# Reordering the last output-projection tiles, the final attend and the matching Pool and Vector work at the end of the attention phase

A Trainium2 kernel in raw Bass, reviewed for correctness before it was run.

## The reference

~~~python
import numpy as np
import jax
import jax.numpy as jnp
def _softmax(x, axis=-1):
    return jax.nn.softmax(x, axis=axis)
def _gelu(x):
    return jax.nn.gelu(x, approximate=True)
def _silu(x):
    return jax.nn.silu(x)
def _sigmoid(x):
    return jax.nn.sigmoid(x)
def _layernorm(x, axis=-1, eps=1e-05):
    m = jnp.mean(x, axis=axis, keepdims=True)
    v = jnp.var(x, axis=axis, keepdims=True)
    return (x - m) / jnp.sqrt(v + eps)
def _scatter_add(tgt, idx, src, axis=0):
    return tgt.at[idx].add(src)
def _segment_sum(src, seg, n):
    return jax.ops.segment_sum(src, seg, n)
kernel_name = 'mk_sandwich_d1_jaxref_r8_c21502'
def setup_inputs(seed: int=0):
    np.random.seed(seed)
    _w = jnp.asarray
    def _L0_attn_setup():
        import jax, jax.numpy as jnp
        import numpy as np
        Q_DIM = 512
        N_HEADS = 32
        HEAD_DIM = 128
        INNER = N_HEADS * HEAD_DIM
        EPS = 1e-06
        def rms_norm(x, w):
            xf = x.astype(jnp.float32)
            var = jnp.mean(xf * xf, axis=-1, keepdims=True)
            return (w.astype(jnp.float32) * xf * jax.lax.rsqrt(var + EPS)).astype(x.dtype)
        key = jax.random.key(seed)
        ks = jax.random.split(key, 12)
        s = 1.0 / np.sqrt(Q_DIM)
        return {'hidden_states': jax.random.normal(ks[0], (2, 256, Q_DIM), dtype=jnp.float32), 'Wq': jax.random.normal(ks[1], (Q_DIM, INNER), dtype=jnp.float32) * s, 'bq': jnp.zeros((INNER,), dtype=jnp.float32), 'Wk': jax.random.normal(ks[2], (Q_DIM, INNER), dtype=jnp.float32) * s, 'bk': jnp.zeros((INNER,), dtype=jnp.float32), 'Wv': jax.random.normal(ks[3], (Q_DIM, INNER), dtype=jnp.float32) * s, 'bv': jnp.zeros((INNER,), dtype=jnp.float32), 'Wo': jax.random.normal(ks[4], (INNER, Q_DIM), dtype=jnp.float32) * s, 'bo': jnp.zeros((Q_DIM,), dtype=jnp.float32), 'gq': jnp.ones((INNER,), dtype=jnp.float32), 'gk': jnp.ones((INNER,), dtype=jnp.float32)}
    _L0_attn_in = _L0_attn_setup()
    def _L0_ffn_setup():
        import jax, jax.numpy as jnp
        import numpy as np
        MAX_THRESHOLD = 1.0 / 8.0
        SCALING = 32.0 / 16.0
        key = jax.random.key(seed)
        ks = jax.random.split(key, 8)
        B_, S, D, O, E, R = (4, 256, 512, 512, 8, 16)
        sd = 1.0 / np.sqrt(D)
        return {'x': jax.random.normal(ks[0], (B_, S, D), jnp.float32), 'W_base': jax.random.normal(ks[1], (O, D), jnp.float32) * sd, 'b_base': jax.random.normal(ks[2], (O,), jnp.float32) * 0.01, 'W_gate': jax.random.normal(ks[3], (E, D), jnp.float32) * sd, 'W_thr': jax.random.normal(ks[4], (1, D), jnp.float32) * sd, 'b_thr': jax.random.normal(ks[5], (1,), jnp.float32) * 0.01, 'A': jax.random.normal(ks[6], (E, R, D), jnp.float32) * sd, 'B': jax.random.normal(ks[7], (O,), jnp.float32)[None, :, None] * jnp.zeros((E, O, R), jnp.float32) + jax.random.normal(jax.random.fold_in(key, 7), (E, O, R), jnp.float32) * (1.0 / np.sqrt(R))}
    _L0_ffn_in = _L0_ffn_setup()
    _d = {'L0_attn_hidden_states': _L0_attn_in['hidden_states'], 'L0_attn_Wq': _L0_attn_in['Wq'], 'L0_attn_bq': _L0_attn_in['bq'], 'L0_attn_Wk': _L0_attn_in['Wk'], 'L0_attn_bk': _L0_attn_in['bk'], 'L0_attn_Wv': _L0_attn_in['Wv'], 'L0_attn_bv': _L0_attn_in['bv'], 'L0_attn_Wo': _L0_attn_in['Wo'], 'L0_attn_bo': _L0_attn_in['bo'], 'L0_attn_gq': _L0_attn_in['gq'], 'L0_attn_gk': _L0_attn_in['gk'], 'L0_ffn_W_base': _L0_ffn_in['W_base'], 'L0_ffn_b_base': _L0_ffn_in['b_base'], 'L0_ffn_W_gate': _L0_ffn_in['W_gate'], 'L0_ffn_W_thr': _L0_ffn_in['W_thr'], 'L0_ffn_b_thr': _L0_ffn_in['b_thr'], 'L0_ffn_A': _L0_ffn_in['A'], 'L0_ffn_B': _L0_ffn_in['B']}
    _x0 = _d['L0_attn_hidden_states']
    _d['L0_attn_hidden_states'] = jax.random.normal(jax.random.fold_in(jax.random.key(seed), 1), (2, 512, 512), dtype=_x0.dtype)
    del _x0
    return _d
def reference(L0_attn_hidden_states, L0_attn_Wq, L0_attn_bq, L0_attn_Wk, L0_attn_bk, L0_attn_Wv, L0_attn_bv, L0_attn_Wo, L0_attn_bo, L0_attn_gq, L0_attn_gk, L0_ffn_W_base, L0_ffn_b_base, L0_ffn_W_gate, L0_ffn_W_thr, L0_ffn_b_thr, L0_ffn_A, L0_ffn_B):
    def _L0_attn_ref(hidden_states, Wq, bq, Wk, bk, Wv, bv, Wo, bo, gq, gk):
        import jax, jax.numpy as jnp
        import numpy as np
        Q_DIM = 512
        N_HEADS = 32
        HEAD_DIM = 128
        INNER = N_HEADS * HEAD_DIM
        EPS = 1e-06
        def rms_norm(x, w):
            xf = x.astype(jnp.float32)
            var = jnp.mean(xf * xf, axis=-1, keepdims=True)
            return (w.astype(jnp.float32) * xf * jax.lax.rsqrt(var + EPS)).astype(x.dtype)
        B, S, _ = hidden_states.shape
        q = hidden_states @ Wq + bq
        k = hidden_states @ Wk + bk
        v = hidden_states @ Wv + bv
        q = rms_norm(q, gq)
        k = rms_norm(k, gk)
        q = q.reshape(B, S, N_HEADS, HEAD_DIM).transpose(0, 2, 1, 3)
        k = k.reshape(B, S, N_HEADS, HEAD_DIM).transpose(0, 2, 1, 3)
        v = v.reshape(B, S, N_HEADS, HEAD_DIM).transpose(0, 2, 1, 3)
        scale = 1.0 / np.sqrt(HEAD_DIM)
        attn = jnp.einsum('bhqd,bhkd->bhqk', q.astype(jnp.float32), k.astype(jnp.float32)) * scale
        attn = jax.nn.softmax(attn, axis=-1)
        out = jnp.einsum('bhqk,bhkd->bhqd', attn, v.astype(jnp.float32))
        out = out.transpose(0, 2, 1, 3).reshape(B, S, INNER).astype(hidden_states.dtype)
        return out @ Wo + bo
    def _L0_ffn_ref(x, W_base, b_base, W_gate, W_thr, b_thr, A, B):
        import jax, jax.numpy as jnp
        import numpy as np
        MAX_THRESHOLD = 1.0 / 8.0
        SCALING = 32.0 / 16.0
        base = jnp.einsum('bsd,od->bso', x, W_base) + b_base
        D = x.shape[-1]
        xf = x.reshape(-1, D)
        gate_logits = jax.nn.softmax(xf @ W_gate.T, axis=-1)
        thresholds = jax.nn.sigmoid(xf @ W_thr.T + b_thr) * MAX_THRESHOLD
        adapted = gate_logits - thresholds
        selected = (adapted >= 0).astype(x.dtype)
        weights = adapted * selected
        wsum = jnp.sum(weights, axis=-1, keepdims=True)
        wsum = jnp.where(wsum == 0, jnp.ones_like(wsum), wsum)
        weights = weights / wsum
        h = jnp.einsum('nd,erd->ner', xf, A)
        moe = jnp.einsum('ner,ne,eor->no', h, weights, B) * SCALING
        out = base + moe.reshape(base.shape)
        return out
    x = L0_attn_hidden_states
    x = x + _layernorm(_L0_attn_ref(_layernorm(x, axis=-1), L0_attn_Wq, L0_attn_bq, L0_attn_Wk, L0_attn_bk, L0_attn_Wv, L0_attn_bv, L0_attn_Wo, L0_attn_bo, L0_attn_gq, L0_attn_gk), axis=-1)
    x = x + _layernorm(_L0_ffn_ref(_layernorm(x, axis=-1), L0_ffn_W_base, L0_ffn_b_base, L0_ffn_W_gate, L0_ffn_W_thr, L0_ffn_b_thr, L0_ffn_A, L0_ffn_B), axis=-1)
    return x
_drawn_inputs = setup_inputs
def setup_inputs(seed=0):
    import zlib
    import numpy as np
    out = dict(_drawn_inputs(seed))
    spreads = {'L0_attn_bq': (0.0, 0.1),
     'L0_attn_bk': (0.0, 0.8),
     'L0_attn_bv': (0.0, 0.1),
     'L0_attn_bo': (0.0, 0.1),
     'L0_attn_gq': (1.0, 0.2),
     'L0_attn_gk': (1.0, 0.2)}
    factors = {'L0_ffn_b_base': 8.0}
    for name, (base, spread) in spreads.items():
        noise = np.random.default_rng([zlib.crc32(name.encode()), seed]).standard_normal(out[name].shape)
        drawn = base * np.exp(spread * noise) if base else spread * noise
        out[name] = jnp.asarray(drawn.astype(out[name].dtype))
    for name, factor in factors.items():
        out[name] = (out[name] * factor).astype(out[name].dtype)
    return out
~~~

## The kernel before

This version passed the check below.

Parts that the change does not touch are left out, as marked.

~~~python
from contextlib import ExitStack
import concourse.bass as bass
from concourse import mybir
F32 = mybir.dt.float32
F32R = mybir.dt.float32r
F16 = mybir.dt.float16
ALU = mybir.AluOpType
ACT = mybir.ActivationFunctionType
AX = mybir.AxisListType
P = 128
def build(nc, x, w_qk, w_vo, tables, bo, w_base, w_in, b_t, b_base, b_thr, out):
    NT = x.shape[0]
    D = x.shape[2]
    C = D // P
    HEADS = w_qk.shape[0]
    INNER = HEADS * P
    PAIRS = HEADS // 2
    TB = NT // 2
    S = TB * P
    TOK = NT * P
    E = 8
    R = P // E
    IN = P + E + 1
    WIDE = 2 * P
    LN_EPS, RMS_EPS = 1e-5, 1e-6
    SCORE_SCALE = float(P) ** -0.5
    assert C == TB == 4 and S == 512
    BY_BATCH = [(par, g) for b in range(2) for par in range(2) for g in (2 * b, 2 * b + 1)]
    vo_top_scratch = nc.dram_tensor("vo_top_scratch", [2, P], F32, kind="Internal").ap()
    qk_top_scratch = nc.dram_tensor("qk_top_scratch", [HEADS, P, 2], F32, kind="Internal").ap()
    q_k_scratch = nc.dram_tensor("q_k_scratch", [HEADS, 2, P, 2, S], F32, kind="Internal").ap()
    with ExitStack() as ctx:
        def sb(name, shape, dt=F32, stack=ctx):
            return stack.enter_context(nc.sbuf_tensor(name, shape, dt))
        def sem(name):
            return ctx.enter_context(nc.semaphore(name))
        ps = ctx.enter_context(nc.psum_tensor("ps", [P, 8, 512], F32))
        SCORE, YB, VB, OB = 0, 4, 6, 7
        X_UP, W_UP, QK_UP, P_UP = 2.0 ** 10, 2.0 ** 14, 2.0 ** 9, 2.0 ** 14
        V_DOWN = 2.0 ** 15 / (D * W_UP * X_UP)
        Q_DOWN = 2.0 ** 14 / (D * W_UP * X_UP)
        O_DOWN = 0.5 / P_UP
        B_UP = W_UP * X_UP * V_DOWN * 0.5 / W_UP
        LEAST = 1e-20
        X = (0, 1, 2, 3, 2, 3, 6, 7)
        SUMS = (5, 5, 7, 1)
        Z = ((4, 5, 6, 7), (7, 6, 7, 6))
        HIDDEN = (2, 2)
        BASE = ((0, 1, 4, 5), (7, 6, 0, 1))
        HW = (6, 4)
# ... lines 51 to 287 left out
        def _(sp):
# ... lines 289 to 316 left out
            def store_qk(h, par, b, count):
# ... lines 318 to 320 left out
                sp.dma_start(q_k_scratch[bass.ds(h, 1), b].rearrange("a p w n -> p (a w) n"),
                             qk_out[:, par, b]).then_inc(stored[par][b], 16)
            def phase_a(i, o, weights=True, tops=True, top=True, unit=3, more=None):
                h, par = 4 * i + o, o % 2
                if tops:
# ... lines 326 to 396 left out
            def load_wo(p):
                sp.wait_ge(wo_lo_ready, 2 * p + 2)
                sp.dma_start(wo_stage[:, :, :], w_vo[bass.ds(p + PAIRS + 1, 1)].rearrange(
                    "a p (h n) -> p (a h) n", h=2)).then_inc(wo_loaded, 16)
            def step(p, s, first=False, weights=True, more=True):
                n = 4 * p + s
                if more:
# ... lines 404 to 411 left out
                if not (first and s < 2):
                    sp.wait_ge(o_product, n - 1)
                    sp.sem_inc(turn_begun, 1)
                sp.dma_start_transpose(pair_k[:, s % 2, 0].rearrange("p i k q -> p (i k) q"),
                                       pair_q[:, 0].rearrange("p i k -> p (i k)")).then_inc(high_turned, 16)
                sp.wait_ge(low_ready, 4 * n + 4)
                sp.sem_inc(turn_begun, 1)
                sp.dma_start_transpose(pair_k[:, s % 2, 1].rearrange("p i k q -> p (i k) q"),
                                       pair_q[:, 1].rearrange("p i k -> p (i k)")).then_inc(low_turned, 16)
            for s in range(4):
                step(0, s, first=True)
# ... lines 423 to 462 left out
        def _(pool):
# ... lines 464 to 544 left out
            ADDED = 4 * HEADS + 4
# ... lines 546 to 560 left out
            def split_o(s, n):
# ... lines 562 to 567 left out
                pool.tensor_tensor(otl[:, sl, cols], o_t[:, sl, :], oth[:, sl, cols],
                                   ALU.subtract).then_inc(otl_ready, 1)
            def step(p, s, par, prepare=True, weights=True):
                n = 4 * p + s
                split_o((s - 2) % 4, n - 2)
                if prepare:
                    scale_k(p + s // 2, (s + 2) % 4)
                if weights:
                    if s == 0:
                        split_wo(p, par, 1, n - 2)
                    if s == 1:
                        split_wv(p + 1, 1 - par, 0, n - 2)
                    if s == 2:
                        split_wv(p + 1, 1 - par, 2, n - 2)
                    if s == 3:
                        split_wo(p + 1, 1 - par, 0, n - 2)
                if prepare:
                    low_k((s + 2) % 4, n + 2)
            split_o(0, 0)
            pool.wait_ge(rms_row_ready, 2)
            scale_k(0, 3)
            last_low_q(2)
            low_k(3, 3)
            scale_k(1, 0)
            split_o(1, 1)
            low_k(0, 4)
            scale_k(1, 1)
            split_wo(1, 1, 0, 1)
            low_k(1, 5)
            last_low_q(3)
            step(1, 0, 1)
            for s in range(1, 4):
                step(1, s, 1)
            with pool.Fori(1, PAIRS // 2 - 1) as i:
                for s in range(4):
                    step(2 * i, s, 0)
                for s in range(4):
                    step(2 * i + 1, s, 1)
            for s in range(4):
                step(PAIRS - 2, s, 0)
            step(PAIRS - 1, 0, 1)
            step(PAIRS - 1, 1, 1, weights=False)
            def low_base(c):
                pool.wait_ge(ffn_hi_ready, c + 1)
                pool.tensor_tensor(wb_lo[:, c, :], wb_stage[:, c, :], f32(wb_hi)[:, c, :],
                                   ALU.subtract).then_inc(ffn_lo_ready, 1)
            low_base(0)
            low_base(1)
            step(PAIRS - 1, 2, 1, prepare=False, weights=False)
            low_base(2)
            low_base(3)
            pool.wait_ge(ffn_hi_ready, C + 1)
            pool.tensor_tensor(bt_lo[:, :], bt_stage, f32(bt_hi[:, :]), ALU.subtract).then_inc(ffn_lo_ready, 1)
            step(PAIRS - 1, 3, 1, prepare=False, weights=False)
            pool.wait_ge(ffn_hi_ready, C + 2)
            pool.tensor_tensor(in_lo, in_stage, f32(in_hi), ALU.subtract).then_inc(ffn_lo_ready, 1)
            split_o(2, 4 * PAIRS - 2)
            def add_ffn(t):
                pool.wait_ge(y_shifted, t + 1)
                pool.wait_ge(ffn_normed, t + 1)
                pool.tensor_tensor(y[:, t, :], y[:, t, :], x_again(t), ALU.add).then_inc(out_ready[0], 1)
            ln_roots(1, 0, TB)
            ln_roots(2, 0, TB)
            ln_roots(1, TB, TB)
            ln_roots(2, TB, TB)
            ln_roots(3, 0, TB)
            pool.wait_ge(out_ready[1], 1)
            add_ffn(0)
            add_ffn(2)
            add_ffn(3)
            for t in range(TB, NT - 1):
                ln_roots(3, t, 1)
            add_ffn(TB)
            add_ffn(TB + 1)
            ln_roots(3, NT - 1, 1)
        @block.scalar
        def _(act):
            def high_wa(h, slot):
                act.wait_ge(qk_up_ready, h + 1)
                for w in range(2):
                    act.activation(wa_hi[:, slot, w], wa_stage[:, slot, w], ACT.Copy,
                                   scale=qk_up[:, slot, w:w + 1]).then_inc(wa_hi_ready, 1)
            def norm_x(*tiles):
                for t in tiles:
                    act.wait_ge(nmr_ready, t // 2 + 1)
                    act.activation(y[:, t, :], y[:, t, :], ACT.Identity, bias=nmr[:, 0, t:t + 1],
                                   scale=rstd[:, 0, t:t + 1]).then_inc(x_normed[0], 1)
            def high_x(b):
                for t in range(TB * b, TB * b + TB):
                    act.wait_ge(x_turned, t + 1)
                    act.activation(xh[:, :, t * P:(t + 1) * P],
                                   ps[:, X[t], :].rearrange("p (c n) -> p c n", c=C), ACT.Copy,
                                   scale=X_UP).then_inc(xh_ready, 1)
            norm_x(0)
            norm_x(2)
            high_x(0)
            high_wa(0, 0)
            high_wa(1, 1)
            norm_x(4)
# ... lines 667 to 690 left out
            act.wait_ge(bias_ready, 2)
            for pos, (par, g) in enumerate(BY_BATCH):
                if pos == 0 or pos == 2:
                    act.wait_ge(q_b_ready, par + 1)
# ... lines 695 to 729 left out
            for pos, (par, g) in enumerate(BY_BATCH[0:6]):
# ... lines 731 to 737 left out
                item(par, g, 2 + par, 8 * (PAIRS - 1) + pos + 1)
            def evacuate_v(item, tile, bank):
                act.wait_ge(v_product, item)
                act.activation(vh[:, tile:tile + 2, :], ps[:, bank, :].rearrange("p (t n) -> p t n", t=2),
                               ACT.Copy, scale=V_DOWN).then_inc(vh_ready, 1)
            def high_k(s, m):
                act.wait_ge(qk_scaled, m + 1)
                act.activation(k_hi[:, s % 2, :], qk_in[:, s, 0, :], ACT.Copy).then_inc(qk_hi_ready, 1)
            def spread(b, bank):
                act.wait_ge(rms_spread, b + 1)
                act.activation(factors(b), ps[:, bank, :], ACT.Copy, scale=QK_UP).then_inc(rms_row_ready, 1)
            high_k(0, 0)
            spread(0, 4)
# ... lines 751 to 753 left out
            def evacuate_o(h, s, n):
                act.wait_ge(o_product, n + 1)
                act.sem_inc(o_begun, 1)
                act.activation(o_t[:, s % 2, :], ps[:, OB, :], ACT.Identity, bias=tab[:, 4, bass.ds(h, 1)],
                               scale=O_DOWN).then_inc(o_t_ready, 1)
            def last_high():
                act.wait_ge(o_product, 4 * PAIRS)
                act.activation(ps[:, VB, :], ps[:, VB, :], ACT.Identity, bias=tab[:, 4, HEADS - 1:HEADS],
                               scale=O_DOWN).then_inc(last_scaled, 1)
                act.wait_ge(last_scaled, 1)
                act.activation(oth[:, 1, S:2 * S], ps[:, VB, :], ACT.Copy).then_inc(last_high_ready, 1)
            def exponentials(n, sl, i):
                act.wait_ge(max_ready, 4 * n + i + 1)
                act.activation(ps[:, SCORE + i, :], ps[:, SCORE + i, :], ACT.Exp, bias=neg_max[:, sl, i:i + 1],
                               scale=-1.0, accum_out=row_sum[:, sl, i:i + 1]).then_inc(exp_ready, 1)
            def high_halves(n, sl, i, first=False):
                if i == 0:
                    act.wait_ge(inv_ready, n + 1)
                    if not first:
                        act.wait_ge(high_turned, 16 * n)
                act.activation(pair_q[:, 0, i, :], ps[:, SCORE + i, :], ACT.Identity,
                               scale=row_inv[:, sl, i:i + 1]).then_inc(high_ready, 1)
            def output(p, s):
                evacuate_o(2 * p + s % 2 - (0 if s >= 2 else 2), (s - 2) % 4, 4 * p + s - 2)
            def step(p, s, par, weights, value=True, prepare=True):
                n = 4 * p + s
                sl = s % 2
# ... lines 781 to 904 left out
            LAST = 4 * PAIRS - 1
# ... lines 906 to 923 left out
        def _(pe):
# ... lines 925 to 928 left out
            pe.wait_ge(const_ready, 5)
            def in_between(bank, count):
                for _ in range(count):
                    pe.matmul(ps[:, bank, :], xh[:, 0, 0:P], xh[:, 0, 0:S], start=True, stop=True)
            def of_constants(bank, count):
                for _ in range(count):
                    pe.matmul(ps[:, bank, 0:2 * P], ident[:, :].bitcast(F16)[:, 0:P], ones[:, :].bitcast(F16),
# ... lines 936 to 949 left out
            def turn_x(b):
                for t in range(TB * b, TB * b + TB):
                    pe.wait_ge(x_normed[t % 2], t // 2 + 1)
                    for c in range(C):
                        ins = pe.transpose(ps[:, X[t], c * P:(c + 1) * P], y[:, t, c * P:(c + 1) * P], ident[:, :])
                    ins.then_inc(x_turned, 1)
            def q_or_k(par, g, slot):
                w, b = g % 2, g // 2
                cols = slice(b * S, (b + 1) * S)
                for c in range(C):
                    ins = three(ps[:, 4 * par + g, :], (wa_hi[:, slot, w, c], wa_lo[:, slot, w, c]),
                                (xh[:, c, cols], xl[:, c, cols]), c == 0, c == C - 1)
                ins.then_inc(qk_product, 1)
            of_constants(4, 24)
            turn_x(0)
# ... lines 965 to 999 left out
            with pe.Fori(1, PAIRS // 2) as i:
                for o in range(-2, 2):
                    phase_a(i, o)
            def v_item(slot, tile, bank):
                for k in range(2):
                    cols = slice((tile + k) * P, (tile + k + 1) * P)
                    for c in range(C):
                        ins = three(ps[:, bank, 2 * P * k:2 * P * (k + 1)], (xh[:, c, cols], xl[:, c, cols]),
                                    (wv_hi[:, slot, c], wv_lo[:, slot, c]), c == 0, c == C - 1)
                ins.then_inc(v_product, 1)
            def column_sums(b, bank):
                for w in range(2):
                    for t in range(TB):
                        col = NT * b + TB * w + t
                        tok = slice((TB * b + t) * P, (TB * b + t + 1) * P)
                        ins = pe.matmul(ps[:, bank, col:col + 1], acc[:, w, tok], ones[:, 0:1],
                                        start=True, stop=True)
                ins.then_inc(col_sums, 1)
            def spread(b, bank):
                pe.wait_ge(rms_ready, b + 1)
                for k in range(TB):
                    col = NT * b + TB + k
                    ins = pe.matmul(ps[:, bank, k * P:(k + 1) * P], rms[:, col:col + 1].broadcast_to([P, P]),
                                    ident[:, :], start=True, stop=True)
                ins.then_inc(rms_spread, 1)
            for pos, (par, g) in enumerate(BY_BATCH):
                if pos == 0 or pos == 2:
# ... lines 1027 to 1037 left out
            pe.wait_ge(var_ready, 5)
            def y_item(slot, tile, bank):
                cols = slice(tile * P, (tile + 1) * P)
                for h in range(2):
                    ins = three(ps[:, bank, :], (oth[:, h, cols], otl[:, h, cols]),
                                (wo_hi[:, slot, h, :], wo_lo[:, slot, h, :]), h == 0, h == 1)
                ins.then_inc(y_product, 1)
            def scores(n, s, first=False):
                sl = s % 2
                queries = pair(qk_in[:, s, 1, :])
                for i in range(TB):
                    if not first:
                        pe.wait_ge(low_ready, 4 * n - 3 + i)
                    rows = slice(i * P, (i + 1) * P)
                    three(ps[:, SCORE + i, :], (queries[:, 0, rows], queries[:, 1, rows]),
                          (k_hi[:, sl, :], k_lo[:, sl, :]), True, True).then_inc(scores_ready, 1)
            def attend(n, sl, b, bank=OB):
                pe.wait_ge(high_turned, 16 * n + 16)
                pe.wait_ge(low_turned, 16 * n + 16)
                d = slice(sl * P, (sl + 1) * P)
                for k in range(TB):
                    ins = three(ps[:, bank, :], (vh[:, TB * b + k, d], vl[:, TB * b + k, d]),
                                (pair_k[:, sl, 0, :, k, :], pair_k[:, sl, 1, :, k, :]), k == 0, k == TB - 1)
                ins.then_inc(o_product, 1)
            def rows(p, s, par, n, wait=True):
                pair, slot = (p, par) if s == 3 else (p - 1, 1 - par)
                pe.wait_ge(otl_ready, n - 1)
                pe.wait_ge(wo_lo_ready, 2 * pair + 2)
                for k in range(2):
                    if wait:
                        pe.wait_ge(y_added, 2 * n - 7 + k)
                    y_item(slot, 2 * ((s + 1) % 4) + k, YB + k)
            def values(p, s, par, n):
                pair, slot = (p + 1, 1 - par) if s == 3 else (p, par)
                pe.wait_ge(wv_lo_ready, 2 * pair + 2)
                pe.wait_ge(vl_ready, n + 1)
                v_item(slot, 2 * ((s + 1) % 4), VB)
            def step(p, s, par):
                n = 4 * p + s
# ... lines 1077 to 1079 left out
                rows(p, s, par, n)
                attend(n - 1, (s - 1) % 2, (s - 1) % 4 // 2)
            pe.wait_ge(qk_lo_ready, 1)
            scores(0, 0, first=True)
            q_or_k(1, 3, 3)
            pe.wait_ge(q_hi_ready, 2 * HEADS)
            pe.wait_ge(wv_lo_ready, 2)
            v_item(0, 0, VB)
            pe.wait_ge(qk_lo_ready, 2)
            scores(1, 1)
            pe.wait_ge(rms_row_ready, 1)
            v_item(0, 2, YB)
            pe.wait_ge(acc_ready, 4 * HEADS + 7)
            column_sums(1, YB + 1)
            pe.wait_ge(vl_ready, 1)
            v_item(0, 4, VB)
            pe.wait_ge(k_out_ready, 2 * HEADS)
            pe.wait_ge(vl_ready, 2)
            attend(0, 0, 0)
            spread(1, YB + 1)
            v_item(0, 6, YB)
            pe.wait_ge(qk_lo_ready, 3)
            scores(2, 2)
            pe.wait_ge(wv_lo_ready, 4)
            pe.wait_ge(vl_ready, 3)
            v_item(1, 0, VB)
            pe.wait_ge(otl_ready, 1)
            attend(1, 1, 0)
            pe.wait_ge(rms_row_ready, 2)
            pe.wait_ge(qk_lo_ready, 4)
            scores(3, 3)
            pe.wait_ge(vl_ready, 4)
            rows(0, 3, 0, 3, wait=False)
            attend(2, 0, 1)
            for s in range(4):
                step(1, s, 1)
            with pe.Fori(1, PAIRS // 2 - 1) as i:
                for s in range(4):
                    step(2 * i, s, 0)
                for s in range(4):
                    step(2 * i + 1, s, 1)
            for s in range(4):
                step(PAIRS - 2, s, 0)
            step(PAIRS - 1, 0, 1)
            step(PAIRS - 1, 1, 1)
            N = 4 * PAIRS - 2
            pe.wait_ge(qk_lo_ready, N + 1)
            scores(N, 2)
            values(PAIRS - 1, 2, 1, N)
            pe.wait_ge(otl_ready, N - 1)
            attend(N - 1, 1, 0)
            pe.wait_ge(qk_lo_ready, N + 2)
            scores(N + 1, 3)
            pe.wait_ge(y_added, 2 * N - 6)
            y_item(0, 6, YB)
            y_item(0, 7, YB + 1)
            pe.wait_ge(otl_ready, N)
            pe.wait_ge(wo_lo_ready, 2 * PAIRS)
            pe.wait_ge(vl_ready, N + 2)
            y_item(1, 0, VB)
            for k in range(2):
                pe.wait_ge(y_added, 2 * N - 5 + k)
                y_item(1, k + 1, YB + k)
            pe.wait_ge(low_ready, 4 * N + 5)
            y_item(1, 3, SCORE)
            attend(N, 0, 1)
            pe.wait_ge(y_added, 2 * N - 3)
            attend(N + 1, 1, 1, bank=VB)
            def last_rows(h):
                for t in range(TB):
                    cols = slice((TB + t) * P, (TB + t + 1) * P)
                    ins = three(ps[:, SCORE + t, :], (oth[:, h, cols], otl[:, h, cols]),
                                (wo_hi[:, 1, h, :], wo_lo[:, 1, h, :]), h == 0, h == 1)
                    if h == 1:
                        ins.then_inc(y_product, 1)
            pe.wait_ge(otl_ready, N + 1)
            pe.wait_ge(y_added, 2 * N)
            last_rows(0)
            pe.wait_ge(last_low_ready, 1)
            last_rows(1)
            in_between(OB, 8)
            def turn_z(b, tiles):
                for k in tiles:
                    pe.wait_ge(z_ready[k % 2], 2 * b + k // 2 + 1)
                    for c in range(C):
                        ins = pe.transpose(ps[:, Z[b][k], c * P:(c + 1) * P],
                                           z[:, k, c * P:(c + 1) * P], ident[:, :])
                    ins.then_inc(z_turned, 1)
            def hidden(b, tiles):
                for k in tiles:
                    t = TB * b + k
                    pe.wait_ge(zl_ready, t + 1)
                    cols = slice(t * P, (t + 1) * P)
                    half = slice(WIDE * (k % 2), WIDE * (k % 2 + 1))
                    for c in range(C):
                        rhs = slice(c * IN, c * IN + WIDE)
                        ins = three(ps[:, HIDDEN[b] + k // 2, half], (zh[:, c, cols], zl[:, c, cols]),
                                    (in_hi[:, rhs], in_lo[:, rhs]), c == 0, c == C - 1)
                    if k == TB - 1:
                        ins.then_inc(hidden_ready, 1)
            def base(b, k, parts=range(C)):
                cols = slice((TB * b + k) * P, (TB * b + k + 1) * P)
                for c in parts:
                    three(ps[:, BASE[b][k], :], (zh[:, c, cols], zl[:, c, cols]),
                          (wb_hi[:, c, :], wb_lo[:, c, :]), c == 0, False)
            def turn_hw(b):
                pe.wait_ge(hw_ready, b + 1)
                for k in range(TB):
                    ins = pe.transpose(ps[:, HW[b], k * P:(k + 1) * P], hw[:, b, k * P:(k + 1) * P], ident[:, :])
                ins.then_inc(hw_turned, 1)
            def experts(b, k):
                pe.wait_ge(hw_lo_ready, b + 1)
                cols = slice(k * P, (k + 1) * P)
                three(ps[:, BASE[b][k], :], (hw_hi[:, b, cols], hw_lo[:, b, cols]), (bt_hi[:, :], bt_lo[:, :]),
                      False, True).then_inc(ffn_product, 1)
            turn_z(0, range(TB))
            pe.wait_ge(ffn_lo_ready, 2 + C)
            pe.wait_ge(y_added, 2 * N + 2)
            hidden(0, range(TB))
            pe.wait_ge(y_added, 2 * N + TB)
            for k in range(TB):
                base(0, k)
            turn_hw(0)
            turn_z(1, (0,))
            pe.wait_ge(hw_lo_ready, 1)
            turn_z(1, (1,))
# ... lines 1206 to 1224 left out
        def _(dve):
            links, measured, roots = [0], [0], [0]
            def link(ins):
                links[0] += 1
                ins.then_inc(chain, 1)
                dve.wait_ge(chain, links[0])
            def y_tile(t):
                return y[:, t, :]
            def tile_stats(src, stage, t):
                dve.bn_stats(stats[:, stage, t, :], src(t)).then_inc(stats_ready, 1)
            def tile_moments(stage, t):
# ... lines 1236 to 1238 left out
            def moments(src, stage, tiles, before=None):
                for j, t in enumerate(tiles):
                    if before:
                        before(t)
                    tile_stats(src, stage, t)
                    if j:
                        tile_moments(stage, tiles[j - 1])
# ... lines 1246 to 1254 left out
            def offsets(stage, t, k):
                tiles = slice(t, t + k)
                wait_roots()
                dve.scalar_tensor_tensor(out=nmr[:, stage, tiles], in0=mv[:, stage, tiles, 0], scalar=-1.0,
                                         in1=rstd[:, stage, tiles], op0=ALU.mult,
                                         op1=ALU.mult).then_inc(nmr_ready, 1)
            def largest_qk(h, par, slot, count, first=False):
                dve.wait_ge(wa_loaded[slot], count)
                dve.tensor_reduce(qk_top[:, par, :], wa_stage[:, slot].rearrange("p w c n -> p w (c n)"), AX.X,
# ... lines 1264 to 1351 left out
            def x_moments(t):
                moments(y_tile, 0, (t, t + 1), before=lambda t: dve.wait_ge(x_loaded[t], 16))
                variances(0, t, 2)
            def largest_of_first(w):
# ... lines 1356 to 1490 left out
            phase_a(PAIRS // 2 - 1, 1, top=False)
            def mean_squares(b, bank):
                cols = slice(NT * b, NT * b + NT)
                dve.wait_ge(col_sums, b + 1)
# ... lines 1495 to 1522 left out
            scores_down(1, 1, 1, 0)
            def first_keys(b, bank):
                dve.wait_ge(rms_spread, b + 1)
                dve.wait_ge(qk_loaded[2 * b], 16)
# ... lines 1527 to 1536 left out
            out_factors()
            def split_v(item, tile, bank):
                dve.wait_ge(vh_ready, item)
                dve.scalar_tensor_tensor(out=vl[:, tile:tile + 2, :],
                                         in0=ps[:, bank, :].rearrange("p (t n) -> p t n", t=2),
                                         scalar=V_DOWN, in1=vh[:, tile:tile + 2, :], op0=ALU.mult,
                                         op1=ALU.subtract).then_inc(vl_ready, 1)
            def add_y(count, tile, bank, to=None):
                dve.wait_ge(y_product, count)
                to = tile if to is None else to
# ... lines 1547 to 1559 left out
            def inverses(n, sl):
# ... lines 1561 to 1563 left out
                dve.tensor_scalar(row_inv[:, sl, :], row_rec[:, sl, :], P_UP, None,
                                  ALU.mult).then_inc(inv_ready, 1)
            def low_halves(n, sl, i, first=False):
                dve.wait_ge(high_ready, 4 * n + i + 1)
                if i == 0 and not first:
                    dve.wait_ge(low_turned, 16 * n)
                dve.scalar_tensor_tensor(out=pair_q[:, 1, i, :], in0=ps[:, SCORE + i, :],
                                         scalar=row_inv[:, sl, i:i + 1],
                                         in1=pair_q[:, 0, i, :], op0=ALU.mult,
                                         op1=ALU.subtract).then_inc(low_ready, 1)
            def add_rows(s, n, to=None):
                for k in range(2):
                    add_y(2 * n - 5 + k, 2 * ((s + 1) % 4) + k, YB + k, to).then_inc(y_added, 1)
            def step(p, s, par, value=True, rows=True, down=True, to=None):
                n = 4 * p + s
# ... lines 1579 to 1596 left out
            store_k(1, 1, 3, 8 * PAIRS)
            split_v(1, 0, VB)
            low_wv(1, 0)
            maxima(1, 1)
            inverses(1, 1)
            mean_squares(1, YB + 1)
            split_v(2, 2, YB)
            for i in range(TB):
                low_halves(1, 1, i)
            low_wv(1, 2)
            split_v(3, 4, VB)
            first_keys(1, YB + 1)
            dve.wait_ge(rms_ready, 2)
            scores_down(2, 0, 0, 1)
# ... lines 1611 to 1614 left out
            inverses(2, 0)
            split_v(4, 6, YB)
            for i in range(TB):
                low_halves(2, 0, i)
            scores_down(3, 1, 1, 1)
            step(0, 3, 0, rows=False)
            dve.wait_ge(y_down_ready, 1)
            dve.wait_ge(y_set, 16)
# ... lines 1623 to 1659 left out
                dve.wait_ge(hidden_ready, b + 1)
                if b == 0:
                    dve.wait_ge(thr_loaded, 16)
                link(dve.tensor_reduce(g_s[:, 2, gb], both(b)[:, :, P:P + E], AX.X, ALU.max))
                dve.tensor_tensor(g_e[:, gb, :], both(b)[:, :, P:P + E], over_experts(b, 2),
                                  ALU.subtract).then_inc(gate_in, 1)
                dve.tensor_scalar(g_s[:, 0, gb], both(b)[:, :, P + E], thr_bias[:, 0:1], None,
                                  ALU.add).then_inc(gate_in, 1)
            def gates(b):
                gb = slice(TB * b, TB * b + TB)
                dve.wait_ge(gate_exp, 2 * b + 2)
                dve.tensor_scalar(g_s[:, 5, gb], g_s[:, 1, gb], 8.0, 8.0, ALU.mult, ALU.add)
                link(dve.tensor_reduce(g_s[:, 3, gb], g_e[:, gb, :], AX.X, ALU.add))
                dve.reciprocal(g_s[:, 6, gb], g_s[:, 5, gb])
                link(dve.reciprocal(g_s[:, 4, gb], g_s[:, 3, gb]))
                link(dve.tensor_tensor(g_p[:, gb, :], g_e[:, gb, :], over_experts(b, 4), ALU.mult))
                link(dve.tensor_tensor(g_w[:, gb, :], g_p[:, gb, :], over_experts(b, 6), ALU.subtract))
                link(dve.tensor_scalar(g_p[:, gb, :], g_w[:, gb, :], 0.0, 2.0, ALU.max, ALU.mult))
                link(dve.tensor_reduce(g_s[:, 7, gb], g_p[:, gb, :], AX.X, ALU.add))
                link(dve.tensor_scalar(g_s[:, 8, gb], g_s[:, 7, gb], 0.0, None, ALU.is_equal))
                link(dve.scalar_tensor_tensor(out=g_s[:, 9, gb], in0=g_s[:, 7, gb], scalar=0.5,
                                              in1=g_s[:, 8, gb], op0=ALU.mult, op1=ALU.add))
                link(dve.reciprocal(g_s[:, 7, gb], g_s[:, 9, gb]))
                link(dve.tensor_tensor(g_w[:, gb, :], g_p[:, gb, :], over_experts(b, 7), ALU.mult))
                dve.tensor_tensor(hw[:, b, :].rearrange("p (t e r) -> p t e r", e=E, r=R),
                                  both(b)[:, :, 0:P].rearrange("p t (e r) -> p t e r", r=R),
                                  g_w[:, gb, :].unsqueeze(3).broadcast_to([P, TB, E, R]),
                                  ALU.mult).then_inc(hw_ready, 1)
            def low_hw(b):
                dve.wait_ge(hw_hi_ready, b + 1)
                dve.tensor_tensor(hw_lo[:, b, :], ps[:, HW[b], :], f32(hw_hi[:, b, :]),
                                  ALU.subtract).then_inc(hw_lo_ready, 1)
            def add_bias(t):
                dve.wait_ge(ffn_product, t + 1)
                return dve.tensor_tensor(x_again(t), ps[:, BASE[t // TB][t % TB], :], bb, ALU.add)
            def add_ffn(t):
                dve.wait_ge(y_shifted, t + 1)
                dve.wait_ge(ffn_normed, t + 1)
                dve.tensor_tensor(y[:, t, :], y[:, t, :], x_again(t), ALU.add).then_inc(out_ready[1], 1)
            N = 4 * PAIRS - 2
            step(PAIRS - 1, 2, 1)
            maxima(N + 1, 1)
            added = 2 * N - 6
            add_y(added + 1, 6, YB).then_inc(y_added, 1)
            inverses(N + 1, 1)
            add_y(added + 2, 7, YB + 1).then_inc(y_added, 1)
            for i in range(TB):
                low_halves(N + 1, 1, i)
            added += 2
            for t, bank in enumerate((VB, YB, YB + 1, SCORE)):
                add_y(added + t + 1, t, bank).then_inc(y_added, 1)
                if t:
                    dve.wait_ge(y_added, added + t)
                    tile_stats(y_tile, 1, t - 1)
            added += TB
            dve.wait_ge(y_added, added)
            tile_stats(y_tile, 1, TB - 1)
            for t in range(TB):
                tile_moments(1, t)
            variances(1, 0, TB)
            offsets(1, 0, TB)
            moments(y_tile, 2, (0, 1), before=add_x)
            last_low()
            moments(y_tile, 2, (2, 3), before=add_x)
            variances(2, 0, TB)
            for t in (TB + 2, TB + 3):
                add_y(added + t - TB + 1, t, SCORE + t - TB).then_inc(y_added, 1)
            offsets(2, 0, TB)
            make_z(0)
            for t in (TB, TB + 1):
                add_y(added + t - TB + 1, t, SCORE + t - TB).then_inc(y_added, 1)
            dve.wait_ge(y_added, added + TB)
            moments(y_tile, 1, range(TB, NT), before=lambda t: low_z(t - TB, 0))
            variances(1, TB, TB)
            offsets(1, TB, TB)
            gate_arguments(0)
            moments(y_tile, 2, range(TB, NT), before=add_x)
            variances(2, TB, TB)
            gates(0)
            offsets(2, TB, TB)
            make_z(1)
            low_hw(0)
            low_z(0, 1)
            dve.wait_ge(bb_loaded, 16)
            for t in range(TB):
                if t == 1:
                    low_z(1, 1)
                add_bias(t).then_inc(ffn_read, 1)
            low_z(2, 1)
            dve.wait_ge(ffn_read, TB)
            moments(x_again, 3, range(TB), before=lambda t: low_z(3, 1) if t == 2 else None)
            variances(3, 0, TB)
            gate_arguments(1)
            offsets(3, 0, TB)
            gates(1)
            add_ffn(1)
            low_hw(1)
            for t in range(TB, NT):
                link(add_bias(t))
                moments(x_again, 3, (t,))
                variances(3, t, 1)
                if t > TB:
                    offsets(3, t - 1, 1)
            t = NT - 1
            link(dve.tensor_scalar(x_again(t), x_again(t), mv[:, 3, t, 0:1], None, ALU.subtract))
            add_ffn(t - 1)
# ... lines 1766 to 1769 left out
def kernel(L0_attn_hidden_states, L0_attn_Wq, L0_attn_bq, L0_attn_Wk, L0_attn_bk, L0_attn_Wv, L0_attn_bv,
# ... lines 1771 to 1776 left out
    D, C = x.shape[-1], x.shape[-1] // P
# ... lines 1778 to 1804 left out
    }
    nc = bacc.Bacc("TRN2", target_bir_lowering=False, num_devices=1)
    arrays = {name: np.ascontiguousarray(a) for name, a in arrays.items()}
    aps = [nc.dram_tensor(name, a.shape, mybir.dt.from_np(a.dtype), kind="ExternalInput").ap()
           for name, a in arrays.items()]
    out = nc.dram_tensor("out", arrays["x"].shape, F32, kind="ExternalOutput").ap()
# ... lines 1811 to 1814 left out
~~~

## The change

The change shortens the tail of the attention phase. The output products of the last pair's first four tiles are issued earlier, so their layer-norm statistics can start sooner. The previous pair's tile 7 moves behind `attend(N, 0, 1)`, where it fills time spent waiting for the last transposes. The final attend is split so that its high-half matmuls start once the high transpose lands, and the filler matmuls after `last_rows(1)` are dropped. Pool splits the third-last output earlier, and the Vector engine follows the new product order.

~~~diff
--- before.py
+++ after.py
@@ -615,11 +615,11 @@
             low_base(1)
             step(PAIRS - 1, 2, 1, prepare=False, weights=False)
             low_base(2)
             low_base(3)
+            step(PAIRS - 1, 3, 1, prepare=False, weights=False)
             pool.wait_ge(ffn_hi_ready, C + 1)
             pool.tensor_tensor(bt_lo[:, :], bt_stage, f32(bt_hi[:, :]), ALU.subtract).then_inc(ffn_lo_ready, 1)
-            step(PAIRS - 1, 3, 1, prepare=False, weights=False)
             pool.wait_ge(ffn_hi_ready, C + 2)
             pool.tensor_tensor(in_lo, in_stage, f32(in_hi), ALU.subtract).then_inc(ffn_lo_ready, 1)
             split_o(2, 4 * PAIRS - 2)
             def add_ffn(t):
@@ -1131,34 +1131,42 @@
             pe.wait_ge(qk_lo_ready, N + 2)
             scores(N + 1, 3)
             pe.wait_ge(y_added, 2 * N - 6)
             y_item(0, 6, YB)
-            y_item(0, 7, YB + 1)
             pe.wait_ge(otl_ready, N)
             pe.wait_ge(wo_lo_ready, 2 * PAIRS)
             pe.wait_ge(vl_ready, N + 2)
             y_item(1, 0, VB)
-            for k in range(2):
-                pe.wait_ge(y_added, 2 * N - 5 + k)
-                y_item(1, k + 1, YB + k)
+            y_item(1, 1, YB + 1)
+            pe.wait_ge(y_added, 2 * N - 5)
+            y_item(1, 2, YB)
             pe.wait_ge(low_ready, 4 * N + 5)
             y_item(1, 3, SCORE)
             attend(N, 0, 1)
             pe.wait_ge(y_added, 2 * N - 3)
-            attend(N + 1, 1, 1, bank=VB)
+            y_item(0, 7, YB + 1)
+            pe.wait_ge(high_turned, 16 * N + 32)
+            for k in range(TB):
+                for v in (vh, vl):
+                    pe.matmul(ps[:, VB, :], v[:, TB + k, P:2 * P], pair_k[:, 1, 0, :, k, :],
+                              start=k == 0 and v is vh, stop=False)
+            pe.wait_ge(low_turned, 16 * N + 32)
+            for k in range(TB):
+                ins = pe.matmul(ps[:, VB, :], vh[:, TB + k, P:2 * P], pair_k[:, 1, 1, :, k, :],
+                                start=False, stop=k == TB - 1)
+            ins.then_inc(o_product, 1)
             def last_rows(h):
                 for t in range(TB):
                     cols = slice((TB + t) * P, (TB + t + 1) * P)
                     ins = three(ps[:, SCORE + t, :], (oth[:, h, cols], otl[:, h, cols]),
                                 (wo_hi[:, 1, h, :], wo_lo[:, 1, h, :]), h == 0, h == 1)
                     if h == 1:
                         ins.then_inc(y_product, 1)
             pe.wait_ge(otl_ready, N + 1)
-            pe.wait_ge(y_added, 2 * N)
+            pe.wait_ge(y_added, 2 * N - 1)
             last_rows(0)
             pe.wait_ge(last_low_ready, 1)
             last_rows(1)
-            in_between(OB, 8)
             def turn_z(b, tiles):
                 for k in tiles:
                     pe.wait_ge(z_ready[k % 2], 2 * b + k // 2 + 1)
                     for c in range(C):
@@ -1701,23 +1709,24 @@
             maxima(N + 1, 1)
             added = 2 * N - 6
             add_y(added + 1, 6, YB).then_inc(y_added, 1)
             inverses(N + 1, 1)
-            add_y(added + 2, 7, YB + 1).then_inc(y_added, 1)
+            add_y(added + 2, 0, VB).then_inc(y_added, 1)
             for i in range(TB):
                 low_halves(N + 1, 1, i)
-            added += 2
-            for t, bank in enumerate((VB, YB, YB + 1, SCORE)):
+            added += 1
+            for t, bank in ((1, YB + 1), (2, YB), (3, SCORE)):
                 add_y(added + t + 1, t, bank).then_inc(y_added, 1)
-                if t:
-                    dve.wait_ge(y_added, added + t)
-                    tile_stats(y_tile, 1, t - 1)
+                dve.wait_ge(y_added, added + t)
+                tile_stats(y_tile, 1, t - 1)
             added += TB
             dve.wait_ge(y_added, added)
             tile_stats(y_tile, 1, TB - 1)
             for t in range(TB):
                 tile_moments(1, t)
             variances(1, 0, TB)
+            added += 1
+            add_y(added, 7, YB + 1).then_inc(y_added, 1)
             offsets(1, 0, TB)
             moments(y_tile, 2, (0, 1), before=add_x)
             last_low()
             moments(y_tile, 2, (2, 3), before=add_x)
~~~

## The check

The check is the build for the chip, then a run in the instruction-level simulator with its race detector on. The run must end, and the outputs must be finite and agree with the reference within bounds. The ways it can end:

A. it passes
B. a data race: two accesses to the same memory (SBUF, PSUM or DRAM) that nothing orders, a PSUM bank conflict among them
C. a semaphore race: a wait that different increments can meet, or an increment or clear that is not ordered with a wait and can change what the wait sees
D. deadlock or hang: instructions wait on each other for ever, whether the build finds the cycle, the simulator stops, or the run times out
E. NaN or inf turns up in an output or on the way
F. wrong values: finite, but they differ from the reference by more than the check allows
G. a read of memory that was never written or still holds another tile's data, or an access out of bounds
H. the build refuses the kernel: no space, an operand or instruction that the hardware rules do not allow, or a check of the builder such as low-precision accumulation
I. the chip stops the program with an error

## The review, before the run

Take PAIRS = 16, so N = 62 and the last steps are 62 and 63.

**y_product against add_y.**
- PE now issues (pair 14, tile 6, YB) as 2N-5, then (15, 0, VB) 2N-4, (15, 1, YB+1) 2N-3, (15, 2, YB) 2N-2, (15, 3, SCORE) 2N-1 and (14, 7, YB+1) 2N.
- DVE consumes 6, 0, 1, 2, 3, 7 with the same counts and banks, and `added` ends at 2N as before. The `tile_stats` waits (2N-4 to 2N-1) name the right adds. Safe.

**PSUM banks.**
- YB and YB+1 are both free at `y_added >= 2N-6`.
- YB is reused after 2N-5, and YB+1 is reused for tile 7 after 2N-3.
- VB is freed by `vl_ready N+2`, then by tile 0's add at 2N-4, which the wait for 2N-3 covers.
- SCORE+0 is freed by `low_ready 4N+5`. `last_rows(0)` needs the tile 3 add, which is 2N-1, and low halves 1 to 3 precede it on DVE.
- `turn_z` into YB+1 follows `z_ready`, which follows the tile 7 add. Safe.

**Split final attend.** There is one `start`, on the first vh matmul. The twelve products are hi·hi, lo·hi and hi·lo, the slices are `P:2*P` and `TB+k`, and both transpose waits equal 16·64. One `o_product` increment remains. Safe.

**Removed `in_between(OB, 8)`.** It produced nothing that is read. OB's evacuation is ordered through `otl_ready N+1`.

**Deadlock.** DVE now waits for tile 0 in VB before `low_halves(63)`. That product needs `otl_ready` 62, which is Pool's step 63 and `evacuate_o(61)`. These depend on attend(61), on `inverses(63)` at most, and on the four `low_base` calls. Moving step 63 ahead of the `C+1` wait shortens the chain. A cycle would need the `wb` high halves to wait for `low_ready` of step 63, which nothing shown does.

**oth/otl reuse: the least trusted place.**
- `y_item(0, 7, YB + 1)` reads `oth[:, h, cols]` and `otl[:, h, cols]` for h = 0 and 1 at columns 7P:8P. It needs pair 14's values.
- These buffers have one slot per head and batch half, with no slot per pair. `last_high` confirms the layout by writing step 63 to `oth[:, 1, S:2 * S]`.
- Step 62 is head 0, batch 1, so `split_o(2, 4 * PAIRS - 2)` overwrites `otl[:, 0, S:2S]`, and the matching high half is rewritten too. That range contains 7P:8P.
- Before the change, tile 7 came before `attend(N, 0, 1)` on PE. The chain `o_product` 63, `evacuate_o(62)`, `o_t_ready`, `split_o(62)` therefore put the overwrite after the read.
- Now tile 7 comes after that attend and also waits for `y_added 2N-3`. `evacuate_o` waits only for `o_product >= 63`, which fires before the tile 7 read is issued. ACT and Pool may then rewrite head 0 while PE still has to load it.
- The first later event that covers the read is `y_product` 2N or `o_product` 64. A hidden wait in `split_o` using the old position, `y_product >= 2N-4`, would now be met by tile 0 of pair 15 and would not help.
- The only rescue is indirect. Pool waits for `ffn_hi_ready C+2` before `split_o(62)`, so ACT would have to produce `in_hi` after `last_high`. Pool's order suggests that `in_hi` is made earlier.
- Head 1 is safe, since `last_high` waits for `o_product` 64.

In simulated time PE may well load the old bytes first, since evacuation and splitting take time. The values could then be right while the accesses stay unordered, so the race detector is the likely first reporter.

**y[:, 7, :].** The moved add and the later SCORE+3 add are both on DVE, with waits on later DVE instructions between them. Safe.

**Numerics.** Only the accumulation order changes.

Chances: A 17%, B 68%, C 2%, D 8%, E 1%, F 3%, G 0.5%, H 0.5%, I 0%.

Forecast: B

## The result

The version failed with a data race.

~~~text
RaceCondition: Single-core race (core 0)
WRITE(oth) without proper synchronization with prior op READ(oth) which is PE instruction #5435, but this WRITE is only synchronized with PE instructions through #5433.
Prior Instruction I-5201 :  PE Matmult out=[dt.float32@ps_set+2560:[[4096, 128], [1, 512]]] in=[dt.float16@wo_lo_set:[[2048, 128], [1, 512]], dt.float16@oth_set+896:[[2048, 128], [1, 128]]] start_tensor_calc=False stop_tensor_calc=False tile_size=(128, 128) tile_position=(0, 0) 
Current Instruction I-1412 :  PL TensorCopy out=[dt.float16@oth_set+512:[[2048, 128], [1, 512]]] in=[dt.float32@o_t_set:[[1024, 128], [1, 512]]]  update:S[oth_ready]++1
~~~

## The repair

A later version passed the same check. Against the failing version:

~~~diff
--- before.py
+++ after.py
@@ -615,18 +615,19 @@
             low_base(1)
             step(PAIRS - 1, 2, 1, prepare=False, weights=False)
             low_base(2)
             low_base(3)
             step(PAIRS - 1, 3, 1, prepare=False, weights=False)
             pool.wait_ge(ffn_hi_ready, C + 1)
             pool.tensor_tensor(bt_lo[:, :], bt_stage, f32(bt_hi[:, :]), ALU.subtract).then_inc(ffn_lo_ready, 1)
             pool.wait_ge(ffn_hi_ready, C + 2)
             pool.tensor_tensor(in_lo, in_stage, f32(in_hi), ALU.subtract).then_inc(ffn_lo_ready, 1)
+            pool.wait_ge(y_product, 8 * PAIRS - 4)
             split_o(2, 4 * PAIRS - 2)
             def add_ffn(t):
                 pool.wait_ge(y_shifted, t + 1)
                 pool.wait_ge(ffn_normed, t + 1)
                 pool.tensor_tensor(y[:, t, :], y[:, t, :], x_again(t), ALU.add).then_inc(out_ready[0], 1)
             ln_roots(1, 0, TB)
             ln_roots(2, 0, TB)
             ln_roots(1, TB, TB)
             ln_roots(2, TB, TB)
~~~

## Why

**What the message names.** The Pool copy writes `oth_set+512` over 512 columns of a 2048-element row. With `oth` indexed as head, then token column, that is head 0, columns 512 to 1023, the second batch. The PE read is at `oth_set+896`, head 0, columns 896 to 1023, which is tile 896/128 = 7. Its output `ps_set+2560` is bank 2560/512 = 5, `YB + 1`, and its other operand is slot 0 of `wo_lo`.

In the changed tail this is `y_item(0, 7, YB + 1)`. The operands alone do not single it out, because loop steps with s = 2 and par = 1 use the same ones. The loops did not change, however, the version before passed, and the only line of the repair sits at the tail.

**The fault.** `y_item(0, 7, YB + 1)` needs pair PAIRS-2's values of head 0 in the second batch. With N = 4·PAIRS - 2, step N produces head 0, second batch, of the last pair. `split_o(2, 4 * PAIRS - 2)` puts it into the same columns of `oth` and `otl`.

Before the change PE issued tile 7 ahead of `attend(N, 0, 1)`. The chain to the overwrite starts at that attend:
- Its last matmul increments `o_product` to N + 1.
- `evacuate_o` waits with `act.wait_ge(o_product, n + 1)` and signals `o_t_ready`.
- Pool then copies `o_t` into `oth`.

PE matmuls complete in program order, so the attend's increment also proved that tile 7's reads were done. The read raises `y_product`, but no printed wait of ACT or Pool on the way to the overwrite uses that count; as far as the printed lines show, its place on PE protected it.

The change puts tile 7 after `attend(N, 0, 1)` and behind `pe.wait_ge(y_added, 2 * N - 3)`. The same `o_product` count now fires before the read is done, and the chain says nothing about it. The message reports this: the read is PE instruction #5435, and the write is synchronized only through #5433. The number of the attend's last matmul is not printed, so #5433 being that matmul is inferred.

**The repair.** `pool.wait_ge(y_product, 8 * PAIRS - 4)` stands directly before `split_o(2, 4 * PAIRS - 2)`. Step n issues products 2n-5 and 2n-4, so step N-1 ends at 2N-6. The tail then issues tile 6 (2N-5), tiles 0, 1, 2 and 3 of the last pair (2N-4 to 2N-1), and tile 7 (2N). Since 2N = 8·PAIRS - 4, the count is met exactly when tile 7's last matmul completes.

Both Pool writes of `split_o`, to `oth` and `otl`, come after the wait. This is a real order between the last read and the overwrite, so it cures the fault and does not merely silence the check. The later version passed, so the wait closes no cycle.

**What is unrelated.** The repair leaves every other part of the change in place. The moved Pool step, the reordered Vector adds, the split of the last attend, the `2 * N - 1` wait and the dropped `in_between(OB, 8)` do not touch the order between tile 7's reads and the chain from `attend(N, 0, 1)` to the overwrite, so they did not cause this failure. Moving tile 7 back before `attend(N, 0, 1)` should restore the old order too (not run).

**Not settled.** The message names only `oth`. The head-0 low half of tile 7 in `otl` has the same reader and the same `split_o`, but the run stopped before showing whether it would be reported. Whether the values came out wrong is also not shown.

## On a chip

The engines run independently and the Trainium skill's architecture overview calls unsynchronised access to the same memory a real hazard, so on a chip Pool could replace head 0's values while PE still loads them for tile 7, giving a silently wrong tile. How often depends on how long PE sits in the `y_added` wait against the evacuation and copy; no chip run is shown.

## The review in hindsight

The review was right. The deciding step was asking which event had protected tile 7's operands and finding that it was only program order on PE: "Before the change, tile 7 came before `attend(N, 0, 1)` on PE." It then followed `o_product`, `evacuate_o`, `o_t_ready` and `split_o`, and saw that this chain now starts before the read.

It recovered the one-slot layout of `oth` from `last_high`, and named `y_product` 2N as the first count that covers the read. That is the count the repair waits for. It also weighed the accidental cover through `ffn_hi_ready C+2` and rightly did not rely on it.

It left open whether ACT or Pool writes the high half; the tool shows Pool, and the printed lines did not settle that. It also checked that a `y_product` wait hidden inside `split_o` at the old count would no longer cover the read; the lines left out do not show whether such a wait exists.

## What to carry to other kernels

When an instruction is moved later on its engine, list every buffer it reads and find the event that lets the next writer in. If that event is a semaphore increment on an instruction it used to precede and now follows, the move removes that ordering although no wait was edited. Then have the writer wait on a count that the moved reader itself raises, recount the increments in the new order to get the number, and check that the new wait closes no cycle.
